# Scratch buffer and wait for the second layer norm of the final row tile

A Trainium2 kernel in raw Bass, reviewed for correctness before it was run.

## The reference

~~~python
import numpy as np
import jax
import jax.numpy as jnp
def _softmax(x, axis=-1):
    return jax.nn.softmax(x, axis=axis)
def _gelu(x):
    return jax.nn.gelu(x, approximate=True)
def _silu(x):
    return jax.nn.silu(x)
def _sigmoid(x):
    return jax.nn.sigmoid(x)
def _layernorm(x, axis=-1, eps=1e-05):
    m = jnp.mean(x, axis=axis, keepdims=True)
    v = jnp.var(x, axis=axis, keepdims=True)
    return (x - m) / jnp.sqrt(v + eps)
def _scatter_add(tgt, idx, src, axis=0):
    return tgt.at[idx].add(src)
def _segment_sum(src, seg, n):
    return jax.ops.segment_sum(src, seg, n)
kernel_name = 'mk_flamingo_gated_d1_seqx_r2_c6c78f'
def setup_inputs(seed: int=0):
    np.random.seed(seed)
    _w = jnp.asarray
    def _rec_inputs():
        import jax
        import jax.numpy as jnp
        _rk = jax.random.key(seed)
        x = -0.0002928 + 1 * jax.random.normal(jax.random.fold_in(_rk, 1), (8, 512, 512), jnp.float32)
        _lenS = 512 - jax.random.randint(jax.random.fold_in(_rk, 7), (8,), 0, max(1, 512 // 4) + 1, jnp.int32)
        _lenS2 = 512 - jax.random.randint(jax.random.fold_in(_rk, 8), (8,), 0, max(1, 512 // 4) + 1, jnp.int32)
        _ctx_1024P = jax.random.normal(jax.random.fold_in(_rk, 11), (8, 16, 512), jnp.float32)
        _ctx_1024c = jax.random.dirichlet(jax.random.fold_in(_rk, 511), 0.3 * jnp.ones((16,), jnp.float32), (8, 512))
        _ctx_1024t = jnp.einsum('bsk,bkd->bsd', _ctx_1024c, _ctx_1024P)
        _ctx_1024t = _ctx_1024t * jax.lax.rsqrt(jnp.mean(jnp.square(_ctx_1024t)) + 1e-12) * 0.953939
        ctx_1024 = -1.52775e-05 + 0.999936 * (_ctx_1024t + 0.3 * jax.random.normal(jax.random.fold_in(_rk, 611), (8, 512, 512), jnp.float32))
        _g = jax.random.normal(jax.random.fold_in(_rk, 9001), (2, 1), jnp.float32)
        _g = jnp.sign(_g) * jnp.maximum(jnp.abs(_g), 1.0) + (_g == 0) * 1.0
        g_xattn = _g[0]
        g_ffn = _g[1]
        return (x, ctx_1024, g_xattn, g_ffn)
    x, ctx_1024, g_xattn, g_ffn = _rec_inputs()
    def _L0_xattn_setup():
        import jax, jax.numpy as jnp
        import numpy as np
        DIM = 512
        NUM_HEADS = 8
        HEAD_DIM = 64
        INNER = NUM_HEADS * HEAD_DIM
        key = jax.random.key(seed)
        ks = jax.random.split(key, 7)
        B, N, M = (8, 256, 2048)
        x = jax.random.normal(ks[0], (B, N, DIM), dtype=jnp.float32)
        context = jax.random.normal(ks[1], (B, M, DIM), dtype=jnp.float32)
        s_in = 1.0 / np.sqrt(DIM)
        s_inner = 1.0 / np.sqrt(INNER)
        Wq = jax.random.normal(ks[2], (DIM, INNER), dtype=jnp.float32) * s_in
        Wk = jax.random.normal(ks[3], (DIM, INNER), dtype=jnp.float32) * s_in
        Wv = jax.random.normal(ks[4], (DIM, INNER), dtype=jnp.float32) * s_in
        Wo = jax.random.normal(ks[5], (INNER, DIM), dtype=jnp.float32) * s_inner
        bo = jax.random.normal(ks[6], (DIM,), dtype=jnp.float32) * 0.01
        return {'x': x, 'context': context, 'Wq': Wq, 'Wk': Wk, 'Wv': Wv, 'Wo': Wo, 'bo': bo}
    _L0_xattn_all = _L0_xattn_setup()
    _L0_xattn_in = {k: v for k, v in _L0_xattn_all.items() if k in ('Wq', 'Wk', 'Wv', 'Wo', 'bo')}
    del _L0_xattn_all
    def _L0_ffn_setup():
        import jax, jax.numpy as jnp
        import numpy as np
        B, N, D, E, R, K = (4, 1024, 512, 8, 128, 2)
        key = jax.random.key(seed)
        ks = jax.random.split(key, 5)
        scale = 0.02
        return {'x': jax.random.normal(ks[0], (B, N, D), dtype=jnp.float32), 'gate_w': jax.random.normal(ks[1], (D, E), dtype=jnp.float32) * scale, 'Wu': jax.random.normal(ks[2], (E, D, R), dtype=jnp.float32) * scale, 'Wv': jax.random.normal(ks[3], (E, D, R), dtype=jnp.float32) * scale, 'Wo': jax.random.normal(ks[4], (E, R, D), dtype=jnp.float32) * scale}
    _L0_ffn_all = _L0_ffn_setup()
    _L0_ffn_in = {k: v for k, v in _L0_ffn_all.items() if k in ('gate_w', 'Wu', 'Wv', 'Wo')}
    del _L0_ffn_all
    return {'x': x, 'ctx_1024': ctx_1024, 'g_xattn': g_xattn, 'g_ffn': g_ffn, 'L0_xattn_Wq': _L0_xattn_in['Wq'], 'L0_xattn_Wk': _L0_xattn_in['Wk'], 'L0_xattn_Wv': _L0_xattn_in['Wv'], 'L0_xattn_Wo': _L0_xattn_in['Wo'], 'L0_xattn_bo': _L0_xattn_in['bo'], 'L0_ffn_gate_w': _L0_ffn_in['gate_w'], 'L0_ffn_Wu': _L0_ffn_in['Wu'], 'L0_ffn_Wv': _L0_ffn_in['Wv'], 'L0_ffn_Wo': _L0_ffn_in['Wo']}
def reference(x, ctx_1024, g_xattn, g_ffn, L0_xattn_Wq, L0_xattn_Wk, L0_xattn_Wv, L0_xattn_Wo, L0_xattn_bo, L0_ffn_gate_w, L0_ffn_Wu, L0_ffn_Wv, L0_ffn_Wo):
    import jax
    import jax.numpy as jnp
    def _L0_xattn_ref(x, context, Wq, Wk, Wv, Wo, bo):
        import jax, jax.numpy as jnp
        import numpy as np
        DIM = 512
        NUM_HEADS = 8
        HEAD_DIM = 64
        INNER = NUM_HEADS * HEAD_DIM
        B, N, _ = x.shape
        M = context.shape[1]
        scale = HEAD_DIM ** (-0.5)
        q = (x @ Wq).reshape(B, N, NUM_HEADS, HEAD_DIM).transpose(0, 2, 1, 3)
        k = (context @ Wk).reshape(B, M, NUM_HEADS, HEAD_DIM).transpose(0, 2, 1, 3)
        v = (context @ Wv).reshape(B, M, NUM_HEADS, HEAD_DIM).transpose(0, 2, 1, 3)
        attn = jax.nn.softmax(jnp.einsum('bhnd,bhmd->bhnm', q, k) * scale, axis=-1)
        out = jnp.einsum('bhnm,bhmd->bhnd', attn, v)
        out = out.transpose(0, 2, 1, 3).reshape(B, N, INNER)
        return out @ Wo + bo
    def _L0_ffn_ref(x, gate_w, Wu, Wv, Wo):
        import jax, jax.numpy as jnp
        import numpy as np
        B, N, D, E, R, K = (4, 1024, 512, 8, 128, 2)
        logits = jnp.einsum('bnd,de->bne', x, gate_w)
        topv, topi = jax.lax.top_k(logits, K)
        w = jax.nn.softmax(topv, axis=-1)
        u = jnp.einsum('bnd,edr->bner', x, Wu)
        v = jnp.einsum('bnd,edr->bner', x, Wv)
        s = jax.nn.silu(u) * v
        Y = jnp.einsum('bner,erd->bned', s, Wo)
        y_sel = jnp.take_along_axis(Y, topi[..., None], axis=2)
        out = jnp.einsum('bnkd,bnk->bnd', y_sel, w)
        return out
    x = x + jnp.tanh(g_xattn[0]) * _L0_xattn_ref(_layernorm(x, axis=-1), ctx_1024, L0_xattn_Wq, L0_xattn_Wk, L0_xattn_Wv, L0_xattn_Wo, L0_xattn_bo)
    x = x + jnp.tanh(g_ffn[0]) * _L0_ffn_ref(_layernorm(x, axis=-1), L0_ffn_gate_w, L0_ffn_Wu, L0_ffn_Wv, L0_ffn_Wo)
    return x
_drawn_inputs = setup_inputs
def setup_inputs(seed=0):
    import zlib
    import numpy as np
    out = dict(_drawn_inputs(seed))
    spreads = {}
    factors = {'L0_xattn_bo': 7.786,
     'L0_ffn_gate_w': 4.291,
     'L0_ffn_Wu': 3.765,
     'L0_ffn_Wv': 3.693,
     'L0_ffn_Wo': 3.691}
    for name, (base, spread) in spreads.items():
        noise = np.random.default_rng([zlib.crc32(name.encode()), seed]).standard_normal(out[name].shape)
        drawn = base * np.exp(spread * noise) if base else spread * noise
        out[name] = jnp.asarray(drawn.astype(out[name].dtype))
    for name, factor in factors.items():
        out[name] = (out[name] * factor).astype(out[name].dtype)
    return out
~~~

## The kernel before

This version passed the check below.

Parts that the change does not touch are left out, as marked.

~~~python
import concourse.bass as bass
from concourse import mybir
from contextlib import ExitStack
F32 = mybir.dt.float32
F16 = mybir.dt.float16
U32 = mybir.dt.uint32
ALU = mybir.AluOpType
ACT = mybir.ActivationFunctionType
AXX = mybir.AxisListType.X
P = 128
XS = 16.0
WS = 256.0
EPS = 1e-5
LN_CHAIN = 6
class Count:
    def __init__(self, value=0):
        self.value = value
    def take(self, n=1):
        now = self.value
        self.value = now + n
        return now
def since(eng, sem, count):
    if count > 0:
        eng.wait_ge(sem, count)
LN_CONSTANTS = (0.25, -0.5, XS)
def layernorm_factors(pool, link, stats, work, cst, rs, nb, n):
# ... lines 27 to 38 left out
    link(pool.tensor_tensor(rs, y, scale, ALU.mult))
    return pool.tensor_tensor(nb, s, rs, ALU.mult)
def bank_uses(B, TT):
    steps = 4 * B
    names = [(n, t) for n in "cx" for t in range(TT)] + [(n, g) for g in (-2, -1) for n in "qk"]
    names += [("v", t) for t in range(TT)]
    def side(g):
        b, j = divmod(g, 4)
        tiles = (4 * (b + 1) + 2 * (j % 2), 4 * (b + 1) + 2 * (j % 2) + 1)
        if b == B - 1:
            return [], []
        return tuple([("x", t), ("c", t)] if j < 2 else [("v", t)] for t in tiles)
    for g in range(steps):
        b, j = divmod(g, 4)
# ... lines 53 to 60 left out
        if b:
            names.append(("out", g - 4))
        if j == 1 and b >= 2:
            names.append(("ranks", b - 2))
        names += second
# ... lines 66 to 68 left out
    names.append(("ranks", B - 1))
    return names
def bank_places(uses, TT):
    steps = 4 * (1 + max(n for kind, n in uses if kind == "v") // TT)
    places, general = {}, []
    for kind, n in uses:
        g = n + 4 if kind == "oT" else 4 * (n // TT - 1) + n % TT // 2
        if kind == "ranks" and 4 * n + 9 < steps - 4:
            places[kind, n] = "MX", (4 * n + 9) % 2, ("oT", 4 * n + 5)
        elif kind == "oT" and g < steps:
            places[kind, n] = "MX", g % 2, g
        elif kind == "c" and n >= TT and n % 2 == 0:
            places[kind, n] = "MX", 1 - g % 2, g
        else:
            places[kind, n] = "G", len(general) % 2, general[-2] if len(general) > 1 else None
            general.append((kind, n))
    return places
def layer(nc, x, ctx_in, g1, wq, wk, wv, wo, bo, g2, gate_w, wu, wvf, wof, out, C):
    B, S, D = x.shape
    E, _, R = wu.shape
    HD = 64
    KC = D // P
    TT = S // P
    K = 2
    TK = TT * K
    PAIRS = D // P
    HB = 2 * PAIRS
    TILES = B * TT
    SC2 = XS * XS
    SHIFT = 44.0
    QS = 1.0 / WS
    UR = 2 * P
    ROWS = B * S
    REGION = UR + ROWS
    BE = ROWS // UR
    UNITS = ROWS * K // UR + E - 1
    HEAD = 8
    ROW = HEAD + 2 * D
    LAST = TILES - TT
    RING, XG, YR = 6, 3, 4
    PASSES = ((0, 0), (0, 1), (1, 0))
    EARLY = (3, B - 2)
    AHEAD, FIRST = 2, 8
# ... lines 112 to 115 left out
    table = nc.dram_tensor("expert_rows", (E * REGION + P, ROW // 2), U32, kind="Internal").ap()
    zero_dram = nc.dram_tensor("zero_rows", (P, ROW // 2), U32, kind="Internal").ap()
    fw_dram = {n: nc.dram_tensor(f"f{n}_split", (P, 2, E, D), F16, kind="Internal").ap() for n in "uvo"}
# ... lines 119 to 121 left out
    hi_uses = {name: k for k, name in enumerate(n for n in uses if n[0] in ("x", "c", "v", "q", "k", "oT"))}
    ctx = ExitStack()
    with ctx:
        sb = lambda name, shape, dt=F32: ctx.enter_context(nc.sbuf_tensor(name, shape, dt))
        ps = lambda name, shape, dt=F32: ctx.enter_context(nc.psum_tensor(name, shape, dt))
        sem = lambda name: ctx.enter_context(nc.semaphore(name))
        W = {n: (sb(f"w{n}_hi", [P, KC, D], F16), sb(f"w{n}_lo", [P, KC, D], F16)) for n in "qkvo"}
        tiles = sb("tiles", [P, 12 * KC * S], F16)
        slab = lambda k, n=1: tiles[:, k * KC * S:(k + n) * KC * S]
        x_in = slab(0, 2).bitcast(F32).rearrange("p (t d) -> p t d", t=TT)
        c_in = slab(2, 2).bitcast(F32).rearrange("p (t d) -> p t d", t=TT)
        chunks = lambda z: z.rearrange("p (c s) -> p c s", c=KC)
        xT = [(chunks(slab(4)), chunks(slab(5))), (chunks(slab(8)), chunks(slab(9)))]
        cT = [(chunks(slab(6)), chunks(slab(7))), (chunks(slab(10)), chunks(slab(11)))]
        FW = {n: tuple(slab(4 * i + 2 * a, 2).rearrange("p (e d) -> p e d", e=E) for a in range(2))
              for i, n in enumerate("uvo")}
        xn = sb("xn", [P, 2, D])
        native = {n: (sb(f"{n}_hi", [P, S], F16), sb(f"{n}_lo", [P, S], F16)) for n in "qk"}
        heads = sb("heads", [P, 4 * 8 * S], F16)
        K1, K2, Q1, Q2 = (heads[:, k * 8 * S:(k + 1) * 8 * S].rearrange("p (s h n) -> p s h n", s=4, h=2)
                          for k in range(4))
        v_flat = sb("V", [P, 2 * TT * HB * (2 * HD + 1)], F16)
        V = v_flat[:].rearrange("p (r t h d) -> p r t h d", r=2, t=TT, h=HB)
        P32 = sb("P32", [P, TT, S])
        Ph = sb("Ph", [P, 2, TT, S], F16)
        Pl = sb("Pl", [P, 2, TT, S], F16)
        O = [sb(f"O{r}", [P, TT, D]) for r in range(2)]
        oT = (sb("oT_hi", [P, KC, P], F16), sb("oT_lo", [P, KC, P], F16))
        second = sb("second_norm", [P, RING * ROW + 4 * D + 2 * D + 4 * D], F16)
        at = Count()
        take = lambda n: second[:, at.take(n):at.value]
        rows = take(RING * ROW).rearrange("p (s c) -> p s c", c=ROW)
        head = rows[:, :, 0:HEAD].bitcast(F32)
        row_words = rows.bitcast(U32)
        X2 = take(4 * D).bitcast(F32).rearrange("p (k d) -> p k d", k=2)
        xn2 = take(2 * D).bitcast(F32)
        x2T = take(4 * D).rearrange("p (k a c n) -> p k a c n", k=2, a=2, c=KC)
        spare_native = second[:, RING * ROW + 4 * D:RING * ROW + 8 * D].rearrange("p (n a s) -> p n a s", n=2, a=2)
        zero_row = second[:, RING * ROW + 10 * D - ROW:RING * ROW + 10 * D]
        O0 = O[0][:].rearrange("p t d -> p (t d)").bitcast(F16)
        end_rows = O0[:, 0:2 * ROW].rearrange("p (s c) -> p s c", c=ROW)
        end_head = end_rows[:, :, 0:HEAD].bitcast(F32)
        end_xn2 = O0[:, 2 * ROW:2 * ROW + 2 * D].bitcast(F32)
        end_X2 = v_flat[:, 0:TT * 2 * D].bitcast(F32).rearrange("p (t d) -> p t d", t=TT)
        end_oT = P32[:].rearrange("p t s -> p (t s)").bitcast(F16) \
            .rearrange("p (t a c n) -> p t a c n", t=TT, a=2, c=KC)
        def row_of(n, words=False):
            if n < LAST + 2:
                return (row_words if words else rows)[:, n % RING, :]
            return (end_rows.bitcast(U32) if words else end_rows)[:, n - LAST - 2, :]
        def row_part(n, a):
            return row_of(n)[:, HEAD + a * D:HEAD + (a + 1) * D]
        def x2_of(n):
            return X2[:, n % 2, :] if n < LAST else end_X2[:, n - LAST, :]
        def xn2_of(n):
            return end_xn2 if n > LAST and n % 2 else xn2
        def native_of(n, g):
            if g == -1:
                return spare_native[:, "qk".index(n), 0], spare_native[:, "qk".index(n), 1]
            return native[n][0][:], native[n][1][:]
        f_slot = [second[:, 0:8 * D], second[:, 8 * D:16 * D],
                  O[1][:].rearrange("p t d -> p (t d)").bitcast(F16)]
        f_raw = [z[:, 0:4 * D].bitcast(F32) for z in f_slot]
        f_split = [z[:, 4 * D:8 * D].rearrange("p (a n) -> p a n", a=2) for z in f_slot]
        tgbo = sb("tgbo", [P, D])
        gate = sb("gate1", [P, 3])
        gate2 = sb("gate2", [P, 3])
        stats = sb("stats", [P, TT, 6])
        work = sb("work", [P, 6, TT])
        rs = sb("rs", [P, TT])
        nb = sb("nb", [P, TT])
        mx = sb("mx", [P, 2, TT])
        row_stats = sb("row_stats", [P, 6])
        mv = sb("row_mean_var", [P, 2, 2])
        ln2 = sb("ln2_factors", [P, 2, 4])
        mneg = sb("mneg", [P, 2 * TT])
        mrow = sb("mrow", [2 * TT, P], F16)
        rec = sb("rec", [P, 2, TT])
        g_stage = sb("gate_w_stage", [P, KC, E])
        Wg = (sb("fg_hi", [P, KC, E], F16), sb("fg_lo", [P, KC, E], F16))
        lg = sb("lg", [P, TT, E])
        top = sb("top", [P, TT, 8])
        idx = sb("idx", [P, TT, 8], U32)
        idf = sb("idf", [P, TT, K])
        gap = sb("gap", [P, TT])
        gexp = sb("gexp", [P, TT])
        den = sb("den", [P, TT])
        w12 = sb("w12", [P, TT, K])
        chosen = sb("chosen", [P, TT, K, E])
        both = sb("both", [P, TT, E], F16)
        rk = sb("rank_counts", [P, TT + 1, E])
        rank = sb("rank", [P, TT, E])
        place = sb("place", [P, TT, K, E])
        pos_f = sb("pos_f", [P, TK])
        pos_st = sb("pos_staged", [P, 2, TK], U32)
        base = sb("base", [P, E])
        early_base = sb("early_base", [P, len(EARLY), E])
        out_rank = sb("outsider_rank", [P, 2, K, E])
        out_pos = sb("outsider_places", [P, K, E], U32)
        out_head = sb("outsider_heads", [P, K, 4])
        junk = sb("junk", [P, 1])
        nt = sb("nt", [P, 2 + len(EARLY), E])
        cum = sb("cum", [P, 4, E])
        wsel = sb("unit_weights", [P, 4, K])
        wu_s = sb("unit_scales", [P, 2, K])
        spare_h = Ph[:].rearrange("p h t s -> p (h t s)").bitcast(F32)
        at = Count()
        take = lambda n: spare_h[:, at.take(n):at.value]
        ue, unit_expert, unit_off, need = (take(UNITS) if k == 0 else take(UNITS).bitcast(U32) for k in range(4))
        uw = take(9 * UNITS).rearrange("p (k u) -> p k u", k=9)
        rows_wait = take(AHEAD).bitcast(U32)
# ... lines 233 to 247 left out
        ST = ps("ST", [P, 2, S])
        MX = ps("MX", [P, 2, S])
        PV = ps("PV", [P, 2, 4, P])
        G = ps("G", [P, 2, S])
        U, Vp = MX[:, 0, 0:UR], MX[:, 1, 0:UR]
        Y = [[ST[:, k, :] for k in range(K)], [PV[:, k].rearrange("p a c -> p (a c)") for k in range(K)]]
# ... lines 254 to 293 left out
        xb_ready = sem("residual_plus_bias_ready")
        x2_st = [sem(f"x2_stored{k}") for k in range(2)]
        x2_stat = sem("x2_row_statistics")
        ln2_ready = sem("ln2_factors_ready")
        xn2_ready = sem("xn2_written")
        row_split = sem("xn2_row_split")
        x2_turned = [sem(f"xn2_turned{k}") for k in range(2)]
        end_ld = sem("last_residuals_loaded")
# ... lines 302 to 335 left out
        QK_DMAS = 12
        STEPS = B * 4
        PIECES = [(n, e) for n in "uvo" for e in range(0, E, 2)]
        def slot_and_use(g):
            return g % 4, g // 4 + 1
        def heads_of(w):
            if w == B - 1:
                first = LAST % RING
                return [(head[:, first:first + 2], 0, 2), (end_head, 2, 2)]
            slots = [(TT * w + t) % RING for t in range(TT)]
            cut = slots.index(0) if 0 in slots[1:] else 0
            runs = [(slots[0], 0, cut), (0, cut, TT - cut)] if cut else [(slots[0], 0, TT)]
            return [(head[:, s0:s0 + n], t0, n) for s0, t0, n in runs]
        def scatters_of(n):
            w, t = divmod(n, TT)
            return scattered[w % 2][t // 2], (w // 2 + 1) * 2 * K * 16
        block = ctx.enter_context(nc.Block())
        @block.sync
        def _(sp):
# ... lines 355 to 378 left out
            def load_residual(n):
                sp.dma_start(X2[:, n, :], xt[0, n]).then_inc(x2_ld[n], 16)
            def load_last_residuals():
                sp.wait_ge(pv_done, (B - 1) * HB)
                sp.dma_start(end_X2, xt[B - 1].rearrange("t p d -> p t d")).then_inc(end_ld, 16)
            def store_x2(n):
# ... lines 385 to 387 left out
                else:
                    sp.wait_ge(end_x2, n - LAST + 1)
                sp.dma_start(out_t[n], x2_of(n)).then_inc(x2_st[k], 16)
            def turn(n):
                k = n % 2
                sp.wait_ge(row_split, n + 1)
                if n == 0:
                    sp.wait_ge(zero_st, 16)
# ... lines 396 to 399 left out
            def load_piece(i):
                n, e = PIECES[i]
                k = i % 3
                since(sp, fw_st[k], i // 3 * 16)
                if i == 2:
                    sp.wait_ge(w_ready, 3)
# ... lines 406 to 442 left out
            def step(b, j):
# ... lines 444 to 477 left out
                if g == STEPS - 6:
                    sp.wait_ge(filled, use["k", g - 1] + 1)
                    sp.wait_ge(filled, use["c", TILES - 1] + 1)
                    for k in range(3):
                        sp.wait_ge(fw_st[k], len(PIECES) // 3 * 16)
# ... lines 483 to 489 left out
            for k in range(2):
                load_split("o", k)
            for n in range(LAST, TILES):
                store_x2(n)
            sp.wait_ge(outsider_st, E * K * 16)
# ... lines 495 to 520 left out
            for r in range(2):
                sp.wait_ge(x2_st[r], TILES // 2 * 16)
                sp.wait_ge(added[r], (UNITS + 1 - r) // 2 * 2 * 16)
        @block.gpsimd
        def _(pool):
# ... lines 526 to 529 left out
            def hold():
                since(pool, held, holds.value)
                nc.gpsimd.tensor_tensor(junk[:], C["ones32"][:, 0:1], C["ones32"][:, 0:1], ALU.mult).then_inc(held, 1)
                holds.take()
# ... lines 534 to 546 left out
            def add_bias(n):
                k = n % 2
                pool.wait_ge(x2_ld[k], (n // 2 + 1) * 16)
                nc.gpsimd.tensor_tensor(X2[:, k, :], X2[:, k, :], tgbo[:], ALU.add).then_inc(xb_ready, 1)
            def add_last_biases(*tiles):
                pool.wait_ge(end_ld, 16)
                for t in tiles:
                    nc.gpsimd.tensor_tensor(end_X2[:, t, :], end_X2[:, t, :], tgbo[:], ALU.add).then_inc(end_bias, 1)
            def row_lo(n):
                pool.wait_ge(xn2_ready, 2 * n + 2)
                nc.gpsimd.tensor_tensor(row_part(n, 1), xn2_of(n), row_part(n, 0), ALU.subtract).then_inc(row_split, 1)
            def scatter(w, *which):
                pool.wait_ge(pos_ready, w + 1)
# ... lines 560 to 586 left out
            def step(b, j):
# ... lines 588 to 591 left out
                last = g == STEPS - 1
                if g >= 5 and not last:
                    factors2(g - 5)
                if b and not last:
                    add_bias(g - 4)
                for hh in range(2):
# ... lines 598 to 602 left out
                    if hh == 0:
# ... lines 604 to 610 left out
                        if g == STEPS - 2:
                            scatter(b - 2, 0)
                        if 2 <= b < B - 1 and j == 3:
                            scatter(b - 2, 4, 5, 6, 7)
                        if 12 <= g < 28 and j < 2:
                            name_outsiders((g - 12) // 4 * 2 + j)
                if 2 <= b < B - 1 and j == 2:
                    scatter(b - 2, 0, 1, 2, 3)
                if g == STEPS - 3:
# ... lines 620 to 622 left out
                if last:
                    scatter(b - 2, 4, 5, 6, 7)
                if j == 3 and b < B - 2:
                    factors(b + 2)
            for b in range(B):
# ... lines 628 to 641 left out
            for r in range(2):
                pool.wait_ge(x2_st[r], TILES // 2 * 16)
            pool.wait_ge(need_ready, 1)
            def unit(s):
# ... lines 646 to 652 left out
                pool.wait_ge(y_taken, K * (s + 1))
                since(pool, added[s % 2], s // 2 * 2 * 16)
                for k in range(K):
                    nc.gpsimd.indirect_dma_start(out_rows, bass.IndirectOffsetOnAxis(ids[:, s, k:k + 1], 0),
                                                 y_sb[:, s % YR, k, :], None, compute_op=ALU.add) \
                        .then_inc(added[s % 2], 16)
            for s in range(UNITS):
                if s == FIRST:
                    pool.wait_ge(need_ready, 2)
                unit(s)
        @block.scalar
        def _(act):
            def bank(name):
                kind, k, _ = place_of[name]
                return (G if kind == "G" else MX)[:, k, :]
            def hi_part(name, dst, scale):
                act.wait_ge(filled, use[name] + 1)
                src = bank(name)
                if dst.shape[-1] != S:
                    src = src.rearrange("p (c n) -> p c n", c=dst.shape[1])
                nc.scalar.activation(dst, src, ACT.Copy, scale=scale).then_inc(hi_done, 1)
            def normalise(n):
                t = n % TT
                act.wait_ge(ln_ready, n // TT + 1)
                nc.scalar.activation(xn[:, t % 2, :], x_in[:, t, :], ACT.Identity,
                                     scale=rs[:, t:t + 1], bias=nb[:, t:t + 1]).then_inc(xn_ready, 1)
            def v_view(r, t, lo):
                return V[:, r, t, :, (HD + 1 if lo else 0):(2 * HD + 1 if lo else HD)]
            def exps(hd, hh, *which):
                for c in which:
                    act.wait_ge(st_filled, hd * 4 + c + 1)
                    since(act, pl_vec if c < 2 else pl_pool, hd * 2 + c % 2 - 1)
                    nc.scalar.activation(P32[:, c, :], ST[:, c % 2, :], ACT.Exp,
                                         scale=0.125 / SC2).then_inc(p_ready, 1)
                    since(act, pv_done, hd - 1)
                    nc.scalar.activation(Ph[:, hh, c, :], ST[:, c % 2, :], ACT.Exp,
                                         scale=0.125 / SC2).then_inc(ph_ready, 1)
            def weight_hi(n):
                act.wait_ge(w_ld[n], 16)
                nc.scalar.activation(W[n][0][:], stage[n][:], ACT.Copy, scale=WS).then_inc(w_hi, 1)
            def turned_hi(n, which="xc"):
                r, t = n // TT % 2, n % TT
                cols = slice(t * P, (t + 1) * P)
                for z in which:
                    hi_part((z, n), (xT if z == "x" else cT)[r][0][:, :, cols], 1.0 if z == "x" else XS)
            def v_hi(n):
                act.wait_ge(filled, use["v", n] + 1)
                nc.scalar.activation(v_view(n // TT % 2, n % TT, False),
                                     bank(("v", n)).rearrange("p (h d) -> p h d", d=HD),
                                     ACT.Copy, scale=QS).then_inc(hi_done, 1)
            def project_hi(n, g):
                if g >= 0:
                    s, turn = slot_and_use(g + 1)
                    act.wait_ge(qk_dma[s], turn * QK_DMAS * 16)
                hi_part((n, g), native_of(n, g)[0], QS)
            def normalise2(n):
                k = n % 2
                act.wait_ge(ln2_ready, n + 1)
                since(act, row_split, n if n <= LAST else n - 1)
                factor = dict(scale=ln2[:, k, 2:3], bias=ln2[:, k, 3:4])
                nc.scalar.activation(xn2_of(n), x2_of(n), ACT.Identity, **factor).then_inc(xn2_ready, 1)
                if RING <= n < LAST + 2:
                    act.wait_ge(*scatters_of(n - RING))
                nc.scalar.activation(row_part(n, 0), x2_of(n), ACT.Identity, **factor).then_inc(xn2_ready, 1)
            def load_tile(b, t):
                nc.scalar.dma_start(x_in[:, t, :], xt[b, t]).then_inc(x_ld[t], 16)
                nc.scalar.dma_start(c_in[:, t, :], ct[b, t]).then_inc(c_ld[t], 16)
            def load_residual(n):
                k = n % 2
                act.wait_ge(x2_st[k], n // 2 * 16)
                act.wait_ge(xn2_ready, 2 * (n - 1))
                nc.scalar.dma_start(X2[:, k, :], xt[n // TT, n % TT]).then_inc(x2_ld[k], 16)
            def gap_exp(w):
                act.wait_ge(gap_ready, w + 1)
                nc.scalar.activation(gexp[:], gap[:], ACT.Exp).then_inc(exp_ready, 1)
            def piece_hi(i):
                k = i % 3
                act.wait_ge(fw_ld[k], (i // 3 + 1) * 16)
                nc.scalar.activation(f_split[k][:, 0, :], f_raw[k], ACT.Copy, scale=WS).then_inc(fw_hi, 1)
            for t in range(TT - 1):
                turned_hi(t, "c")
            normalise(0)
            turned_hi(TT - 1, "c")
            normalise(1)
            turned_hi(0, "x")
            normalise(2)
            turned_hi(1, "x")
            normalise(3)
            turned_hi(2, "x")
            turned_hi(3, "x")
            weight_hi("k")
            project_hi("q", -2)
            weight_hi("v")
            project_hi("k", -2)
            for n in "qk":
                project_hi(n, -1)
            act.wait_ge(const_ld, 48)
            nc.scalar.activation(gate[:, 1:2], gate[:, 0:1], ACT.Tanh).then_inc(tanh_done, 1)
            nc.scalar.activation(gate2[:, 1:2], gate2[:, 0:1], ACT.Tanh).then_inc(tanh2_done, 1)
            act.wait_ge(gw_ld, 16)
            nc.scalar.activation(Wg[0][:], g_stage[:], ACT.Copy, scale=WS).then_inc(gw_hi, 1)
            v_hi(0)
            weight_hi("o")
            for t in range(1, TT):
                v_hi(t)
            def step(b, j):
                g = 4 * b + j
                more = b < B - 1
                proj = g < STEPS - 2
                hd = b * HB + 2 * j
                ahead = 4 * (b + 1) + 2 * (j % 2)
                def side(n):
                    turned_hi(n) if j < 2 else v_hi(n)
                loads = j == 2 and b < B - 2
                exps(hd, 0, 0, 1)
                if loads:
# ... lines 769 to 777 left out
                if b == 0:
                    piece_hi(3 * j)
                if more and j < 2:
                    for n in (ahead, ahead + 1):
                        normalise(n)
# ... lines 783 to 798 left out
                exps(hd + 1, 1, 2)
                if j == 1 and b >= 2:
                    gap_exp(b - 2)
                if b == 0:
# ... lines 803 to 809 left out
            for t in range(TT):
                act.wait_ge(end_filled, t + 1)
                nc.scalar.activation(end_oT[:, t, 0], end_turned[t].rearrange("p (c n) -> p c n", c=KC),
                                     ACT.Copy).then_inc(end_hi, 1)
            for n in range(LAST - 2, TILES):
                normalise2(n)
            gap_exp(B - 2)
            gap_exp(B - 1)
            def unit_hi(s):
                act.wait_ge(m_filled, 2 * s + 1)
                nc.scalar.activation(uT[:, s % 2, 0, :], turned_f[0], ACT.Copy).then_inc(t_hi, 1)
            def results(s):
                r = s % 2
                act.wait_ge(w_sel, s + 1)
                since(act, added[r], (s // 2 - 1) * 2 * 16)
                for k in range(K):
                    act.wait_ge(y_filled, s * K + k + 1)
                    nc.scalar.activation(y_sb[:, s % YR, k, :], Y[r][k], ACT.Identity,
                                         scale=wu_s[:, r, k:k + 1]).then_inc(y_taken, 1)
            unit_hi(0)
            for r in range(2):
                act.wait_ge(x2_st[r], TILES // 2 * 16)
            for s in range(UNITS):
                act.wait_ge(u_filled, s + 1)
                nc.scalar.activation(th, U, ACT.Tanh, scale=0.5 / (XS * WS)).then_inc(tanh_ready, 1)
                if s < UNITS - 1:
                    unit_hi(s + 1)
                act.wait_ge(s_done, s + 1)
                since(act, y_filled, (s - 1) * K)
                nc.scalar.activation(sT[0][:, s % 2 * UR:(s % 2 + 1) * UR], s32, ACT.Copy).then_inc(s_hi, 1)
                if s:
# ... lines 841 to 843 left out
        def _(dve):
# ... lines 845 to 848 left out
            def bank(name):
                kind, k, _ = place_of[name]
                return (G if kind == "G" else MX)[:, k, :]
            def lo_part(name, dst, hi_view, scale):
                dve.wait_ge(hi_done, hi_uses[name] + 1)
# ... lines 854 to 898 left out
            def x2_rows(n):
# ... lines 900 to 911 left out
                link(nc.vector.bn_stats(row_stats[:], x2_of(n)))
                since(dve, ln2_ready, n - 1)
                nc.vector.bn_aggr(mv[:, k, :], row_stats[:]).then_inc(x2_stat, 1)
            def last_lo(t):
# ... lines 916 to 919 left out
            def last_row_lo(n):
                dve.wait_ge(xn2_ready, 2 * n + 2)
                nc.vector.tensor_tensor(row_part(n, 1), xn2_of(n), row_part(n, 0), ALU.subtract).then_inc(row_split, 1)
            def take_turned(n):
                dve.wait_ge(filled, use["x2T", n] + 1)
# ... lines 925 to 941 left out
            def logit_gap(w):
# ... lines 943 to 945 left out
                link(last)
                since(dve, exp_ready, w)
                nc.vector.tensor_tensor(gap[:], top[:, :, 1:2].rearrange("p t o -> p (t o)"),
                                        top[:, :, 0:1].rearrange("p t o -> p (t o)"), ALU.subtract).then_inc(gap_ready, 1)
# ... lines 950 to 1125 left out
            def step(b, j):
# ... lines 1127 to 1159 left out
                if nmax:
                    max_rows(mxn + 8, odd)
                if j == 1 and b >= 2:
                    logit_gap(b - 2)
                probs_lo(hd + 1, 1, 0)
                if b == 0:
                    piece_lo(3 * j + 1)
                if b:
                    lo_part(("oT", g - 4), oT[1][:], oT[0][:], 1.0)
                if j == 1 and b >= 2:
                    best_two(b - 2)
                if j == 2 and 2 <= b < B - 1:
                    places(b - 2)
                if g == 10:
                    outsiders()
                if more:
                    side(ahead)
                if j == 3 and b < B - 2:
                    for t in range(TT):
                        statistics(TT * (b + 2) + t)
# ... lines 1180 to 1182 left out
                head_out(hd, b % 2)
                if j == 1 and b >= 2:
                    take_ranks(b - 2)
                if b == 0:
# ... lines 1187 to 1193 left out
            for t in range(TT):
                last_lo(t)
            for n in range(LAST, TILES):
                x2_rows(n)
            take_logits(LAST - 2)
# ... lines 1199 to 1225 left out
            def unit_weights(s):
# ... lines 1227 to 1234 left out
                link(nc.vector.tensor_tensor(wsel[:, 2, :], wsel[:, 0, :], wsel[:, 1, :], ALU.add))
                since(dve, y_taken, (s - 1) * K)
                nc.vector.tensor_tensor(wu_s[:, s % 2, :], wsel[:, 2, :], valid[:, s, :], ALU.mult).then_inc(w_sel, 1)
            unit_lo(0)
# ... lines 1239 to 1257 left out
        def _(pe):
            def bank(name):
                kind, k, since_ = place_of[name]
                if kind == "G":
                    if since_:
                        pe.wait_ge(evacuated, use[since_] + 1)
                    return G[:, k, :]
                if name[0] == "ranks":
                    pe.wait_ge(evacuated, use[since_] + 1)
                elif name[0] == "oT":
                    pe.wait_ge(mx_taken, min(since_ + 2, STEPS) * 2 * TT)
                else:
                    pe.wait_ge(mrow_ready, since_ + 2)
                return MX[:, k, :]
            def product(out_, parts, n0=0, n1=None):
                n1 = len(parts) if n1 is None else n1
                for n in range(n0, n1):
                    a, m = parts[n]
                    last = nc.tensor.matmul(out_, a, m, start=(n == 0), stop=(n == len(parts) - 1))
                return last
            def split_parts(stat, mov):
                return [(stat(a, c), mov(m, c)) for c in range(KC) for a, m in PASSES]
            def transposes(name, src):
                g = bank(name)
# ... lines 1282 to 1289 left out
            def v_parts(n):
                r, t = n // TT % 2, n % TT
                return split_parts(lambda a, c: cT[r][a][:, c, t * P:(t + 1) * P], lambda m, c: W["v"][m][:, c, :])
            def v_tile(n):
                product(bank(("v", n)), v_parts(n)).then_inc(filled, 1)
            def qk_parts(n, g):
                b, pair = divmod(g + 2, PAIRS)
                act_t = (xT if n == "q" else cT)[b % 2]
                return split_parts(lambda a, c: W[n][a][:, c, pair * P:(pair + 1) * P],
                                   lambda m, c: act_t[m][:, c, :])
            def row_max_scores(g, k):
# ... lines 1301 to 1304 left out
                if k == 1:
                    since(pe, mrow_ready, g)
                else:
                    since(pe, mx_taken, g * (2 * TT) + k - (1 if k > 1 else 0))
                b, j = divmod(g - 2, 4)
                if k == 0 and b >= 1:
                    pe.wait_ge(evacuated, use[("ranks", b - 2) if j == 1 and 2 <= b < B - 1 else ("oT", g - 6)] + 1)
                if k == 1 and g >= 2 and b < B - 1 and j < 2:
                    pe.wait_ge(evacuated, use["c", TT * (b + 1) + 2 * j] + 1)
                nc.tensor.matmul(MX[:, (k + g) % 2, :], Q1[:, s, h, t * P:(t + 1) * P], K1[:, s, h, :],
# ... lines 1315 to 1318 left out
            def scores(b, j, k):
                hh, c = divmod(k, TT)
                n = b * (HB * TT) + 8 * j + k
                if k == 0:
                    pe.wait_ge(m_dma[j], (b + 1) * 32)
                since(pe, ph_ready, n - 1)
                cols = slice(c * P, (c + 1) * P)
                nc.tensor.matmul(ST[:, c % 2, :], K1[:, j, hh, cols], Q1[:, j, hh, :], start=True, stop=False)
                nc.tensor.matmul(ST[:, c % 2, :], K2[:, j, hh, cols], Q2[:, j, hh, :],
                                 start=False, stop=True).then_inc(st_filled, 1)
            def weighted(hd, t):
                r, h, hh = hd // HB % 2, hd % HB, hd % 2
                if t == 0:
                    pe.wait_ge(pl_vec, hd * 2 + 2)
                    pe.wait_ge(pl_pool, hd * 2 + 2)
                    since(pe, o_ready, hd - 1)
                cols = slice(t * P, (t + 1) * P)
                out_ = PV[:, hh, t, :]
# ... lines 1337 to 1350 left out
            def turn_rows(n):
                g = bank(("x2T", n)).bitcast(F16)
                pe.wait_ge(row_split, n + 1)
                for a in range(2):
                    for c in range(KC):
# ... lines 1356 to 1412 left out
            def step(b, j):
# ... lines 1414 to 1429 left out
                for k in range(4):
                    n = "qk"[k // 2]
                    scores(b, j, k)
                    maxima(2 * k)
                    if proj and k % 2 == 0:
                        if j == 2 and k == 0:
                            last_head(0)
                        dst = bank((n, g))
# ... lines 1438 to 1440 left out
                    maxima(2 * k + 1)
                    if k == 2 or k == 0 and (j != 2 or not proj):
                        last_head(k // 2)
                    if proj and k % 2 == 1:
                        product(dst, parts[n], 6).then_inc(filled, 1)
                scores(b, j, 4)
# ... lines 1447 to 1468 left out
                weighted(hd, 3)
                if j == 1 and b >= 2:
                    ranks(b - 2)
                if more:
# ... lines 1473 to 1496 left out
            def unit_transposes(s):
                r = s % XG
                pe.wait_ge(rows_ld[r], (s // XG + 1) * 16)
                for a, taken in ((0, t_hi), (1, t_lo)):
                    since(pe, taken, s)
                    for c in range(KC):
                        for k in range(K):
# ... lines 1504 to 1513 left out
            def down(s, e):
                pe.wait_ge(s_lo, s + 1)
                r = s % 2
                for t in range(K):
                    since(pe, y_taken, (s - 2) * K + t + 1)
                    for a, m in PASSES:
                        w = FW["o"][m][:, bass.ds(e, 1), :].rearrange("p o n -> p (o n)")
# ... lines 1521 to 1523 left out
            def expert_of(s):
                if s == FIRST:
                    pe.wait_ge(table_ready, 4)
                return pe.value_load(unit_expert[0:1, s:s + 1], min_val=0, max_val=E - 1)
            pe.wait_ge(table_ready, 1)
            pe.wait_ge(evacuated, len(uses))
# ... lines 1530 to 1534 left out
            for s in range(UNITS):
                pe.wait_ge(t_hi, s + 1)
                pe.wait_ge(t_lo, s + 1)
                since(pe, a_done, s)
                up("u", U, e, s, u_filled)
                if s < UNITS - 1:
                    unit_transposes(s + 1)
                since(pe, s_done, s)
                up("v", Vp, e, s, v_filled)
                if s:
# ... lines 1545 to 1549 left out
def program(nc, x, ctx_1024, g_xattn, g_ffn, wq, wk, wv, wo, bo, gate_w, wu, wvf, wof, out):
    B, S, D = x.shape
    E = wu.shape[0]
    TT, UR, ROWS = S // P, 2 * P, B * S
    UNITS = ROWS * 2 // UR + E - 1
    with ExitStack() as ctx:
        sb = lambda name, shape, dt=F32: ctx.enter_context(nc.sbuf_tensor(name, shape, dt))
        written = ctx.enter_context(nc.semaphore("constants_written"))
        C = {"ident": sb("identity", [P, P]), "ident16": sb("identity16", [P, P], F16),
# ... lines 1559 to 1565 left out
        with nc.sbuf_tensor("wide_ones", [P, P], F32) as wide, nc.sbuf_tensor("above", [P, P], F32) as above, \
# ... lines 1567 to 1598 left out
_INS = ["x", "ctx_1024", "g_xattn", "g_ffn", "L0_xattn_Wq", "L0_xattn_Wk", "L0_xattn_Wv", "L0_xattn_Wo",
        "L0_xattn_bo", "L0_ffn_gate_w", "L0_ffn_Wu", "L0_ffn_Wv", "L0_ffn_Wo"]
def kernel(**inputs):
# ... lines 1602 to 1607 left out
    for name in _INS:
        a = _np.ascontiguousarray(inputs[name])
        arrays[f"in_{name}_dram"] = a
        args.append(nc.dram_tensor(f"in_{name}_dram", a.shape, _mybir.dt.from_np(a.dtype), kind="ExternalInput").ap())
    out = nc.dram_tensor("out_0_dram", (8, 512, 512), _mybir.dt.float32, kind="ExternalOutput").ap()
    program(nc, *args, out)
    r = _run(nc, [arrays], core_ids=[0])
    return r.results[0]["out_0_dram"]
~~~

## The change

The normalised fp32 row of the last tile moves from `end_xn2`, which it shared with tile 29, to `X2[:, 0, :]`, a residual slot that no later tile needs. ScalarE then no longer has to wait for tile 29's low half to be split before it normalises tile 31. In place of the `row_split` wait it waits until the even tiles' residual rows in that slot have been stored. This shortens the serial tail between attention and the expert units.

~~~diff
--- before.py
+++ after.py
@@ -173,9 +173,11 @@
             return row_of(n)[:, HEAD + a * D:HEAD + (a + 1) * D]
         def x2_of(n):
             return X2[:, n % 2, :] if n < LAST else end_X2[:, n - LAST, :]
         def xn2_of(n):
-            return end_xn2 if n > LAST and n % 2 else xn2
+            if n == TILES - 1:
+                return X2[:, 0, :]
+            return end_xn2 if n == LAST + 1 else xn2
         def native_of(n, g):
             if g == -1:
                 return spare_native[:, "qk".index(n), 0], spare_native[:, "qk".index(n), 1]
             return native[n][0][:], native[n][1][:]
@@ -707,9 +709,12 @@
                 hi_part((n, g), native_of(n, g)[0], QS)
             def normalise2(n):
                 k = n % 2
                 act.wait_ge(ln2_ready, n + 1)
-                since(act, row_split, n if n <= LAST else n - 1)
+                if n < TILES - 1:
+                    since(act, row_split, n if n <= LAST else n - 1)
+                else:
+                    act.wait_ge(x2_st[0], LAST // 2 * 16)
                 factor = dict(scale=ln2[:, k, 2:3], bias=ln2[:, k, 3:4])
                 nc.scalar.activation(xn2_of(n), x2_of(n), ACT.Identity, **factor).then_inc(xn2_ready, 1)
                 if RING <= n < LAST + 2:
                     act.wait_ge(*scatters_of(n - RING))
~~~

## The check

The check is the build for the chip, then a run in the instruction-level simulator with its race detector on. The run must end, and the outputs must be finite and agree with the reference within bounds. The ways it can end:

A. it passes
B. a data race: two accesses to the same memory (SBUF, PSUM or DRAM) that nothing orders, a PSUM bank conflict among them
C. a semaphore race: a wait that different increments can meet, or an increment or clear that is not ordered with a wait and can change what the wait sees
D. deadlock or hang: instructions wait on each other for ever, whether the build finds the cycle, the simulator stops, or the run times out
E. NaN or inf turns up in an output or on the way
F. wrong values: finite, but they differ from the reference by more than the check allows
G. a read of memory that was never written or still holds another tile's data, or an access out of bounds
H. the build refuses the kernel: no space, an operand or instruction that the hardware rules do not allow, or a check of the builder such as low-precision accumulation
I. the chip stops the program with an error

## The review, before the run

Sizes: B = 8, TT = 4, TILES = 32, LAST = 28. Only n = 31 changes behaviour. Tiles 28 and 30 keep `xn2` and tile 29 keeps `end_xn2`, as before.

**Former users of `X2[:, 0, :]`.** The last tenant is tile 26.
- VectorE updates it and runs `bn_stats` on it. Both precede `x2_stat`, which feeds the factors and `ln2_ready`, and ScalarE waits for `ln2_ready` at 32.
- Pool's `add_bias(26)` precedes VectorE's work on the tile.
- `normalise2(26)` reads the slot earlier on ScalarE itself.
- The remaining reader is SP's store `sp.dma_start(out_t[n], x2_of(n)).then_inc(x2_st[k], 16)`. Only the new wait orders that DMA read before the new write.

**The new wait.** `act.wait_ge(x2_st[0], LAST // 2 * 16)` asks for 224. Even stores 0 to 26 number 14, so 14 × 16 = 224 is the right total if only those stores can count. Stores 28 and 30 use the same semaphore, because k = n % 2 puts them on `x2_st[0]` as well. They read `end_X2` and wait only for `end_x2`, at 1 and 3.

SP need not hold those stores until the new wait has passed. The wait also needs `ln2_ready` at 32, which comes after VectorE's `x2_rows(31)`. VectorE runs `x2_rows(28)` first, so store 28 is normally already issued when ScalarE reaches the wait.

**Is store 26 known complete before store 28 is issued?**
- `load_residual(26)` waits for `x2_st[0]` at 13 × 16 = 208, which covers stores 0 to 24.
- No `load_residual(28)` exists to wait for 224. The last four residuals come through `load_last_residuals`, which waits on `pv_done`.
- The other visible waits on `x2_st` ask for `TILES // 2 * 16` = 256, which is the full total and therefore unambiguous.
- Issue order on SP does not settle it. The Trainium skill's page on DMA says that completion is not FIFO per issuing engine, and that two DMAs in flight on one semaphore can fill each other's count.

From 208, ten engine completions of store 26 plus six of store 28 reach 224 while store 26 is still reading `X2[:, 0, :]`. All 16 increments of store 28 would do the same. This count can be met by different increments. In places the kernel keeps a semaphore per slot (`x2_ld[k]`, `fw_st[k]`) or waits for a full total. Each earlier `x2_st` wait is safe because the next store of that parity depends on the load it guards. This is the place to trust least.

**Dropping the `row_split` wait.** It protected `end_xn2` from tile 29's unread data, and tile 31 no longer writes there. `row_part(31, 0)` is `end_rows[:, 1]`, used by no other tile. The `row_split` counts are unchanged, and the splitter still waits for `xn2_ready` at 64. The old version already left tiles 30 and 31 unordered through ScalarE, so their splits should be in order on one engine.

**Later use of `X2[:, 0, :]`.** The unit work on PE starts after `pe.wait_ge(evacuated, len(uses))`, which should follow tile 31's transposes and so its split. Unit buffers that alias `second` are not all visible. This leaves a small chance of an ordinary data race.

**Deadlock.** Store 26 depends on tile 26's residual being complete and on nothing from `normalise2(31)`. The wait is always met.

**Shapes and numerics.** `X2[:, 0, :]` is `[P, D]` fp32, the same as `end_xn2`. The writer and the splitter both go through `xn2_of`, so they agree. The slot is fully written before it is read, and no PSUM is touched. In a usual run store 26 finishes long before, so values should be right; the fault would be one of ordering.

The version passes only if a wait in the omitted lines orders store 26 before store 28 or holds store 28 until the new wait has passed, or if the detector takes same-queue stores as ordered.

Chances: A 25%, B 10%, C 59%, D 2%, E 0.5%, F 1.5%, G 1%, H 0.5%, I 0.5%.

Forecast: C.

## The result

The version failed with a semaphore race.

~~~text
SemaphoreRace: Activation (I-5601) waits for semaphore $154 x2_stored0 >= 224, which can be met by SP (I-894) (incremented it to 224) and also by SP (I-909) (incremented it to 256): on hardware the wait may pass after either.
~~~

## The repair

A later version passed the same check. Against the failing version:

~~~diff
--- before.py
+++ after.py
@@ -707,19 +707,19 @@
                     s, turn = slot_and_use(g + 1)
                     act.wait_ge(qk_dma[s], turn * QK_DMAS * 16)
                 hi_part((n, g), native_of(n, g)[0], QS)
             def normalise2(n):
                 k = n % 2
                 act.wait_ge(ln2_ready, n + 1)
                 if n < TILES - 1:
                     since(act, row_split, n if n <= LAST else n - 1)
                 else:
-                    act.wait_ge(x2_st[0], LAST // 2 * 16)
+                    act.wait_ge(x2_st[0], TILES // 2 * 16)
                 factor = dict(scale=ln2[:, k, 2:3], bias=ln2[:, k, 3:4])
                 nc.scalar.activation(xn2_of(n), x2_of(n), ACT.Identity, **factor).then_inc(xn2_ready, 1)
                 if RING <= n < LAST + 2:
                     act.wait_ge(*scatters_of(n - RING))
                 nc.scalar.activation(row_part(n, 0), x2_of(n), ACT.Identity, **factor).then_inc(xn2_ready, 1)
             def load_tile(b, t):
                 nc.scalar.dma_start(x_in[:, t, :], xt[b, t]).then_inc(x_ld[t], 16)
                 nc.scalar.dma_start(c_in[:, t, :], ct[b, t]).then_inc(c_ld[t], 16)
             def load_residual(n):
~~~

## Why

**The fault.** Tile 31's normalised row now goes into `X2[:, 0, :]`, last used by tile 26. SP's store of that tile still reads the slot by DMA, so ScalarE must not write until that store is done. The failing version orders this with:

`act.wait_ge(x2_st[0], LAST // 2 * 16)`

With LAST = 28 the wait asks for 224. Each store adds 16, so 224 is the fourteenth store on `x2_st[0]`. If the stores go out in tile order, those are the even tiles 0 to 26. (The calls for tiles below 28 are left out; the last four come from `for n in range(LAST, TILES):`.)

The semaphore does not stop at 224. In `.then_inc(x2_st[k], 16)` k is the parity of n (the line that sets it is left out; `load_residual` and the totals of `TILES // 2 * 16` agree with it), so tiles 28 and 30 add to it too, taking it to 240 and 256. The wait shown for them is `sp.wait_ge(end_x2, n - LAST + 1)`, and nothing shown makes them wait for ScalarE to pass its 224.

**The message.** SP's I-894 brought the count to 224 and its I-909 brought it to 256. By count, 256 / 16 = 16, so I-909 is the sixteenth and last store on this semaphore. In the loop's order that is tile 30. The checker objects that the wait may pass after either store, so it does not name the store it stands for. Why the message picks the increment to 256 and not the one to 240 is not settled.

**How the count can mislead.** `load_residual(26)` waits for 13 × 16 = 208, so the stores of the even tiles 0 to 24 have landed. No later load waits for 224: the last four residuals come through `load_last_residuals`, which waits on `pv_done`. Unless a line left out holds store 28 back until store 26 has landed, ten engine increments of store 26 and six of store 28 take 208 to 224 while store 26 is unfinished.

**Why the other visible waits pass.** The wait in `load_residual(n)` asks for `n // 2 * 16`. The next store of that parity is tile n's own, and it needs the residual which that load brings. It therefore cannot add to the count before the wait passes. The waits for `TILES // 2 * 16` ask for the final total. The new wait had neither property.

**The repair.** One line changes: the wait now asks for `TILES // 2 * 16`, which is 256. All sixteen stores on `x2_st[0]` are needed for that, and none comes after them. The value can only mean that every store on the semaphore has landed, the one that reads the slot included. This is a cure and not only a quieter checker: the wait now implies what the write needs. The version passed.

The larger wait adds a dependence on the stores of tiles 28 and 30. These read `end_X2` and wait for `end_x2`; no visible wait makes them depend on `normalise2(31)`, and the passing run shows no deadlock.

**What was not at fault.** The new `xn2_of`, the use of `X2[:, 0, :]` as scratch, and leaving out the `row_split` wait for the last tile all stay in the repaired version.

**Not settled.** No run shows a damaged value. The time that the longer wait costs is not shown either. A separate semaphore for the stores of tiles 28 to 31 would also make 224 unambiguous for this wait; the other waits for the total would then have to change (not run).

## On a chip

It could do harm, though only in a narrow window: the Trainium skill's page on DMA says that two DMAs in flight on one semaphore can fill each other's count, so ScalarE could overwrite `X2[:, 0, :]` while the tile-26 store still reads it, and output rows would receive normalised values. That rests on the page and on the code shown, with some SP lines left out; no chip run is shown, and store 26 would have to be still unfinished when engines complete store 28.

## The review in hindsight

The review was right in letter and place. The deciding step was to go on counting past 224: "Stores 28 and 30 use the same semaphore, because k = n % 2 puts them on `x2_st[0]` as well." It then looked for anything that holds those stores back, found that `load_residual(28)` does not exist, and contrasted the new wait with the safe ones.

One claim goes too far: "All 16 increments of store 28 would do the same." The DMA page says that an engine's semaphore increment lands only after every earlier write from that engine. If both stores spread over the same sixteen engines, as transfers of 128 partitions do when the partitions are the slowest dimension on both sides, all sixteen increments of store 28 would mean that store 26's data had landed. The mixed count, ten and six, is the sound example.

The review's example used the store that reaches 240, while the tool named the one that reaches 256. Both are later stores on the same semaphore, so the cause is the same.

## What to carry to other kernels

When a change adds a wait for a middle value of a DMA semaphore, list every increment after that value and find what keeps each from being issued before the wait passes, or what holds it back until the counted ones have landed. Check whether every later increment depends on the waiter or is held back until the counted ones have landed. If one is neither, the candidates are a wait that holds it back until the counted ones have landed, the final total, as in the passing version, once it is checked that none of the added increments depends on the waiter, or a separate semaphore for the later transfers. Look hardest where a steady loop ends, since the last trips often load by another path and lose the wait that ordered the earlier ones.
